# A change to a kernel

A Trainium2 kernel in raw Bass. Each change is traced through the code before it is run; then its result is given, and at the end why.

## The inputs

From the reference program:

~~~python
kernel_name = 'mk_seq_preln_d1_jaxref_r8_e315f4'
~~~

The reference program's inputs, by name, type and shape:

~~~text
L0_attn_x: float32 [1, 2048, 128]
L0_attn_W_in: float32 [576, 128]
L0_attn_dw_weight: float32 [256, 4]
L0_attn_dw_bias: float32 [256]
L0_attn_W_bc: float32 [4096, 256]
L0_attn_W_out: float32 [128, 256]
L0_attn_skip: float32 [256]
L0_attn_A_log: float32 [32, 32]
L0_attn_dt_bias: float32 [32]
L0_ffn_W1: float32 [512, 128]
L0_ffn_b1: float32 [512]
L0_ffn_W2: float32 [128, 512]
L0_ffn_b2: float32 [128]
L0_ffn_scale: float32 []
~~~

## The kernel

This version passes the check below. Parts that the changes do not touch are left out, as marked.

~~~python
from contextlib import ExitStack
import numpy as np
import concourse.bass as bass
from concourse import mybir
F32 = mybir.dt.float32
BF16 = mybir.dt.bfloat16
ALU = mybir.AluOpType
ACT = mybir.ActivationFunctionType
P = 128
T = 2048
DM = 128
DI = 256
NH = 32
NS = 32
DH = DI // NH
KC = 4
FF = 512
L = 32
TB = 256
NB = T // TB
CH = TB // L
G = NH // 4
GC = G * CH
HG = GC // 2
TT = T // P
NQ = 4
U = G * TB
LN_EPS = 1e-5
NORM_EPS = 1e-8
DT_MIN, DT_MAX, K_MAX = 1e-4, 0.1, 0.5
FG = 4
FT = T // FG
def mixer_kernel(nc, a):
    with ExitStack() as ctx:
        def sb(name, shape, dt=F32):
            return ctx.enter_context(nc.sbuf_tensor(name, shape, dt))
        def sem(name):
            return ctx.enter_context(nc.semaphore(name))
# ... lines 39 to 43 left out
        skip = sb("skip", [P, 2])
        dt_bias = sb("dt_bias", [P, NH])
        sel3 = sb("sel3", [3 * NH, NH * NS], BF16)
        coef = sb("coef", [P, NH * NS])
        a_ch = sb("a_ch", [P, G])
        band = sb("band", [P, 60])
        ident = sb("ident", [P, P])
        causal = sb("causal", [P, L])
        one = sb("one", [P, 1])
        a_exp = sb("a_exp", [P, NS])
        ln_stats = sb("ln_stats", [P, TT, 6])
        ln_mv = sb("ln_mv", [P, TT, 2])
        ln_rstd = sb("ln_rstd", [P, TT])
        xnT = sb("xnT", [P, T])
        x1 = xnT[:, :].rearrange("p (i d) -> p i d", d=DM)
        x4 = sb("x4", [P, TB])
        xt = sb("xt", [P, 2, DM])
        raw = sb("raw", [P, NQ, GC, L])
        x4b = sb("x4b", [3 * NH, TB], BF16)
        rt = sb("rt", [P, TB])
        rt3_all = sb("rt3", [P, NQ, TB], BF16)
        rt3 = rt3_all[0:3 * NH]
# ... lines 66 to 70 left out
        Z = sb("Z", [P, 2, GC, L + 1])
        S = sb("S", [P, 2, GC, L + 1])
        E = sb("E", [P, 2, GC, L])
        C = sb("C", [P, 2, GC, L])
        VR = sb("VR", [P, 2, TB + KC - 1])
        V = sb("V", [P, 2, TB])
        GS = sb("GS", [P, 2, TB])
        YG = sb("YG", [P, 2, TB])
        carry = sb("carry", [P, 2, G, DH])
        ub = sb("ub", [P, GC, L])
        vb = sb("vb", [P, 2, 2, G, 4 * DH])
        VT = YG[:, :, :].rearrange("p a (c l) -> p a c l", l=L)
        psi_end = rt3_all[:, 0:2, :].rearrange("p q t -> p (q t)").bitcast(F32).rearrange(
            "p (i k g c) -> p i k g c", i=2, k=2, g=G)
        rt_hi = VR[:, 0, KC - 1:].bitcast(BF16)[:, 0:TB]
        rt_mid = VR[:, 0, KC - 1:].bitcast(BF16)[:, TB:2 * TB]
        raw_flat = raw[:, :].rearrange("p q a l -> p q (a l)")
        kraw = [raw_flat[:, 1, 512 * gh:512 * gh + 512].rearrange("p (a m) -> p a m", m=4 * DH) for gh in range(2)]
        st_t, st_z, st_s = (raw_flat[:, 1, 1024 + 128 * i:1152 + 128 * i].rearrange(
            "p (k g d) -> p k g d", k=2, g=G) for i in range(3))
        conv = raw_flat[:, 1, 1408:1920].rearrange("p (h t) -> p h t", h=2)
# ... lines 92 to 94 left out
        GM = raw[:, 0]
        ET = raw[:, 0:2]
# ... lines 97 to 109 left out
        scale = wv[:, 1156:1157]
# ... lines 111 to 115 left out
        ps = ctx.enter_context(nc.psum_tensor("ps", [P, 8, 512], F32))
        psf = ps[:, :, :].rearrange("p b c -> p (b c)")
        def slot(gh):
            return psf[:, 1024 * gh:1024 * gh + 1024]
        def slot3(gh):
            return slot(gh).rearrange("p (a l) -> p a l", l=L)
# ... lines 122 to 141 left out
        gate_ready = sem("gate_ready")
        conv_step = sem("conv_step")
        tail_ready = sem("tail_ready")
        v_ready = sem("v_ready")
        vt_ready = sem("vt_ready")
        w_mm = sem("w_mm")
        sq_ready = sem("sq_ready")
        raw_ready = sem("raw_ready")
        nrm_mm = sem("nrm_mm")
        root = sem("root")
        rt_step = sem("rt_step")
        rt3_ready = sem("rt3_ready")
        r_mm = sem("r_mm")
        normed = sem("normed")
        ec = sem("ec")
        ec_pool = sem("ec_pool")
        et_ready = sem("et_ready")
        psi_ready = sem("psi_ready")
        ub_zero = sem("ub_zero")
        ub_ready = sem("ub_ready")
# ... lines 162 to 171 left out
        yg_step = sem("yg_step")
# ... lines 173 to 179 left out
        h_mm = sem("h_mm")
        h_ready = sem("h_ready")
        o_mm = sem("o_mm")
        o_step = sem("o_step")
        stored = sem("stored")
        REC = 2 * 2 * L
        EC = 22
        EC_OF = {(i, gh): i + 11 * gh for i in range(1, 12) for gh in range(2)}
        RT = 15
        ORDER = ((0, 0), (1, 0), (0, 1), (1, 1), (2, 0), (3, 0), (2, 1), (3, 1))
        SLOT = (3, 0, 1, 3, 0, 1, 0, 1)
        AFTER = (0, 0, 0, 1, 2, 3, 5, 6)
        PRO_XN = 2 * TT + 2 + 1
        PRO_EXP = 2 * TT + 2 + TT + 3
        PRO_PAR = PRO_EXP + 21
        PRO_SPLIT = PRO_PAR + 4
        PRO_ACT = 1 + 4 + 3 + 4
        FV_XN = 4 + TT
        block = ctx.enter_context(nc.Block())
        loads = [(w_in, a["w_in"]), (coef, a["sel"]), (a_ch, a["A_ch"]), (band, a["band"]), (ident, a["ident"]),
                 (causal, a["causal"]), (conv_w, a["conv_w"]), (conv_b, a["conv_b"]), (skip, a["skip"]),
                 (w_out, a["w_out"])]
        NLOAD = len(loads) + 7
        @block.sync
        def _(sp):
            sp.dma_start(xin, a["x"].rearrange("(i p) d -> p i d", p=P)).then_inc(x_loaded, 16)
            for dst, src in loads:
                full = dst[:, :] if len(dst.shape) == 2 else dst[:, :, :]
                sp.dma_start(full, src).then_inc(w_loaded, 16)
            sp.dma_start(dt_bias[:, :], a["dt_bias"].partition_broadcast(P)).then_inc(w_loaded, 16)
            for r in range(0, P, NH):
                sp.dma_start(a_exp[r:r + 32, :], a["A_log"]).then_inc(w_loaded, 16)
            for half in range(2):
                sp.dma_start(w_bc[:, half, :], a["w_bc"][half]).then_inc(w_loaded, 16)
            xtiles = a["x"].rearrange("(b i p) d -> b p i d", i=2, p=P)
            x4_dram = a["x4"]
            sp.wait_ge(pro_act, PRO_ACT)
            sp.dma_start(x4_dram, xT4).then_inc(x4_stored, 16)
            sp.wait_ge(x4_stored, 16)
            x4_blocks = x4_dram.rearrange("p (b t) -> b p t", t=TB)
            for k in range(3):
                if k == 0:
                    sp.wait_ge(pro, PRO_SPLIT)
                sp.dma_start(a["x4b"][NH * k:NH * k + NH, :], xsplit[k][0:NH, :]).then_inc(x4_stored, 16)
            sp.wait_ge(x4_stored, 64)
            x4b_blocks = a["x4b"].rearrange("p (b t) -> b p t", t=TB)
            def block_rows(b):
                sp.dma_start(x4[:, :], x4_blocks[b]).then_inc(x4_ready, 16)
                sp.dma_start(x4b[:, :], x4b_blocks[b]).then_inc(x4_ready, 16)
                sp.wait_ge(x_loaded, 16)
                sp.wait_ge(x1_ready, b + 1)
                sp.dma_start(xt[:, :, :], xtiles[b]).then_inc(xt_loaded, 16)
            block_rows(0)
            with sp.Fori(1, NB) as b:
                sp.wait_ge(x4_stored, 64)
                sp.wait_ge(rt_step, RT * b)
                block_rows(b)
            sp.wait_ge(w_mm, 8 * NB)
            sp.dma_start(w1, a["w1"]).then_inc(ffn_w, 16)
            sp.dma_start(w2, a["w2"]).then_inc(ffn_w, 16)
            sp.dma_start(b2b, a["b2"].partition_broadcast(P)).then_inc(ffn_w, 16)
            sp.dma_start(b1, a["b1"]).then_inc(ffn_w, 16)
            sp.dma_start(scale, a["scale"].partition_broadcast(P)).then_inc(ffn_w, 16)
            sp.wait_ge(fv, FV_XN)
            sp.dma_start(lt[0:1, :].rearrange("o (t d) -> o t d", d=DM), xn2[1:17, 0, :]).then_inc(lt_moved, 16)
            yd = a["y"].rearrange("(i p) d -> p i d", p=P)
            for f in range(FG):
                sp.wait_ge(o_step, 2 * (f + 1))
                sp.dma_start(yd[:, 4 * f:4 * f + 4, :], yout[:, 4 * f:4 * f + 4, :]).then_inc(stored, 16)
            sp.wait_ge(stored, 16 * FG)
        @block.tensor
        def _(pe):
            def d_rows(b):
                pe.wait_ge(x4_ready, 32 * b + 32)
                pe.wait_ge(normed, 8 * b)
                for gh in range(2):
                    for g4 in range(4):
                        g = 4 * gh + g4
                        mm = pe.matmul(slot(gh)[:, TB * g4:TB * g4 + TB], coef[:, P * g:P * g + P], x4[:, :],
                                       start=True, stop=True)
                    mm.then_inc(coef_mm, 1)
            def dt_rows(b):
                for gh in range(2):
                    pe.wait_ge(d_out, 2 * b + gh + 1)
                    for g4 in range(4):
                        g = 4 * gh + g4
                        mm = pe.matmul(slot(gh)[:, TB * g4:TB * g4 + TB], sel3[:, P * g:P * g + P], x4b[:, :],
                                       start=True, stop=True)
                    mm.then_inc(coef_mm, 1)
            def value_gate(b, k):
                if k or isinstance(b, int) and b == 0:
                    pe.wait_ge(gm_ready, 8 * b)
                else:
                    pe.wait_ge(normed, 8 * b - 4)
                for half in range(2):
                    col = DI * k + P * half
                    mm = pe.matmul(ps[:, 6 + k, TB * half:TB * half + TB], w_in[:, col:col + P],
                                   xnT[:, bass.ts(b, TB)], start=True, stop=True)
                mm.then_inc(val_mm, 1)
            def bc_and_scales(b, between):
                def products(k):
                    q, gh = k // 2, k % 2
                    if k >= 2:
                        pe.wait_ge(raw_ready, 8 * b + k - 1)
                    for g4 in range(4):
                        col = (q * G + 4 * gh + g4) * P
                        for half in range(2):
                            mm = pe.matmul(slot(gh)[:, TB * g4:TB * g4 + TB], w_bc[:, half, col:col + P],
                                           V[:, half, :], start=(half == 0), stop=(half == 1))
                    mm.then_inc(w_mm, 1)
                def sums(k):
                    q, gh = k // 2, k % 2
                    pe.wait_ge(sq_ready, 8 * b + k + 1)
                    if k == 0:
                        pe.wait_ge(yg_step, 3 * b)
                    for g4 in range(4):
                        g = 4 * gh + g4
                        mm = pe.matmul(ps[32 * q:32 * q + 32, 4, 0:TB], band[:, 28 - 4 * g:60 - 4 * g],
                                       sq[:, k % 2, TB * g4:TB * g4 + TB], start=(g == 0), stop=(g == G - 1))
                    mm.then_inc(nrm_mm, 1)
                def scale(k):
                    q, gh = ORDER[k]
                    if k in (0, 4):
                        pe.wait_ge(rt3_ready, 8 * b + k + 4)
                        pe.wait_ge(rt_step, RT * b + (8 if k == 0 else RT))
                    if k == 0:
                        pe.wait_ge(gate_ready, b + 1)
                    if k in (1, 2):
                        pe.wait_ge(raw_ready, 8 * b + 6 + k)
                    if AFTER[k]:
                        pe.wait_ge(normed, 8 * b + AFTER[k])
                    for g4 in range(4):
                        g = 4 * gh + g4
                        mm = pe.matmul(slot(SLOT[k])[:, TB * g4:TB * g4 + TB], sel3[:, P * g:P * g + P], rt3[:, q, :],
                                       start=True, stop=True)
                    mm.then_inc(r_mm, 1)
                pe.wait_ge(v_ready, 2 * b + 2)
                pe.wait_ge(coef_used, 10 * b + 10)
                for k in range(8):
                    products(k)
                    if k in between:
                        between[k]()
                    if k >= 1:
                        sums(k - 1)
                    if k == 6:
                        scale(0)
                scale(1)
                sums(7)
                for k in range(2, 8):
                    scale(k)
            def scores(b, gh, between={}):
                nxt = b + 2 if not isinstance(b, int) or b + 1 < NB else NB
                pe.wait_ge(ec, EC * b + 11 * gh + 11)
                pe.wait_ge(ec_pool, 6 * b + 3 * gh + 3)
                pe.wait_ge(kraw_ready, 2 * b + gh + 1)
                if gh == 0:
                    pe.wait_ge(normed, 8 * b + 4)
                    pe.wait_ge(x1_ready, b + 1)
                    pe.wait_ge(vr_ready, nxt)
                    pe.wait_ge(gate_ready, b + 1)
                else:
                    pe.wait_ge(gm_ready, 8 * b + 4)
                pe.sem_inc(begun, 1)
                for m in range(HG // 4):
                    if m in between:
                        between[m](b + 1)
                    for r in range(4):
                        for comp in range(2):
                            for j in range(4):
                                bank = (j + r) % 4
                                gc = HG * gh + (HG // 4) * bank + m
                                rows = slice(32 * j, 32 * j + 32)
                                mm = pe.matmul(ps[rows, 4 + bank, L * m:L * m + L], E[rows, comp, gc, :],
                                               C[rows, comp, gc, :], start=(comp == 0), stop=(comp == 1))
                mm.then_inc(g_mm, 1)
            def chunk_inputs(b, gh):
                pe.wait_ge(et_ready, 4 * b + 2 * gh + 2)
                pe.wait_ge(ub_ready, 32 * b + 32)
                if gh == 0:
                    pe.wait_ge(root, 2 * b + 2)
                else:
                    pe.wait_ge(gm_ready, 8 * b + 4)
                pe.sem_inc(begun, 1)
                for c in range(CH):
                    for comp in range(2):
                        for g4 in range(4):
                            gc = (4 * gh + g4) * CH + c
                            col = 4 * DH * (2 * c + comp)
                            mm = pe.matmul(ps[32 * g4:32 * g4 + 32, 4, col:col + 4 * DH], ET[:, comp, gc, :],
                                           ub[:, gc, :], start=True, stop=True)
                mm.then_inc(k_mm, 1)
            def outputs(b):
                pe.wait_ge(gm_ready, 8 * b + 8)
                for c in range(CH):
                    pe.wait_ge(vb_ready, 32 * b + 4 * c + 5)
                    for g in range(G):
                        gc = g * CH + c
                        out = ps[32 * (g % 4):32 * (g % 4) + 32, 4, (g // 4) * TB + c * L:(g // 4) * TB + c * L + L]
                        pe.matmul(out, ub[:, gc, :], GM[:, gc, :], start=True, stop=False)
                        pe.matmul(out, vb[:, c % 2, 0, g, :], C[:, 0, gc, :], start=False, stop=False)
                        mm = pe.matmul(out, vb[:, c % 2, 1, g, :], C[:, 1, gc, :], start=False, stop=True)
                    mm.then_inc(y_mm, 1)
            def projection(b):
                pe.wait_ge(yg_step, 3 * b + 3)
                for i in range(2):
                    for half in range(2):
                        mm = pe.matmul(ps[:, 5, DM * i:DM * i + DM], YG[:, half, P * i:P * i + P], w_out[:, half, :],
                                       start=(half == 0), stop=(half == 1))
                mm.then_inc(out_mm, 1)
            pe.wait_ge(w_loaded, 16 * NLOAD)
            for i in range(TT):
                pe.wait_ge(pro, PRO_XN + i)
                pe.transpose(psf[:, DM * i:DM * i + DM], xin[:, i, :], ident[:, :]).then_inc(pro_pe, 1)
            for i in range(TT):
                pe.wait_ge(pro_act, 1 + i // 4 + 1)
                mm = pe.matmul(psf[:, 2048 + 64 * i:2048 + 64 * i + 64], xnT[:, P * i:P * i + P],
                               w_in[:, 2 * DI:], start=True, stop=True)
            mm.then_inc(pro_pe, 1)
            pe.wait_ge(pro, PRO_PAR)
            for i in range(TT):
                mm = pe.transpose(psf[:, P * i:P * i + P], par[:, i].rearrange("p k h -> p (k h)"), ident[:, :])
            mm.then_inc(pro_pe, 1)
            pe.wait_ge(pro_act, PRO_ACT)
            def early(b):
                chunk_inputs(b, 0)
                value_gate(b + 1, 0)
            d_rows(0)
            dt_rows(0)
            value_gate(0, 0)
            bc_and_scales(0, {0: lambda: value_gate(0, 1)})
            early(0)
            with pe.Fori(1, NB - 1) as b:
                scores(b - 1, 0, {3: d_rows, 5: dt_rows})
                chunk_inputs(b - 1, 1)
                scores(b - 1, 1)
                outputs(b - 1)
                bc_and_scales(b, {0: lambda: value_gate(b, 1), 1: lambda: projection(b - 1)})
                early(b)
            scores(NB - 2, 0, {3: d_rows, 5: dt_rows})
            chunk_inputs(NB - 2, 1)
            scores(NB - 2, 1)
            outputs(NB - 2)
            bc_and_scales(NB - 1, {0: lambda: value_gate(NB - 1, 1), 1: lambda: projection(NB - 2)})
            chunk_inputs(NB - 1, 0)
            scores(NB - 1, 0)
            chunk_inputs(NB - 1, 1)
            scores(NB - 1, 1)
            outputs(NB - 1)
            projection(NB - 1)
            for i in range(TT):
                pe.wait_ge(fv, 4 + i + 1)
                pe.transpose(psf[:, DM * i:DM * i + DM], xn2[:, i, :], ident[:, :]).then_inc(fp, 1)
            pe.wait_ge(lt_moved, 16)
            pe.wait_ge(x1_ready, NB + 1)
            def token(t, lo=0, n=DM, step=1):
                return lt[0:1, (t - 1) * DM + lo:(t - 1) * DM + lo + (n - 1) * step + 1:step]
            for r in range(4):
                pe.matmul(ps[:, 4, DM * r:DM * r + DM], token(2 + 2 * r), token(1 + 2 * r), start=True, stop=True)
            for q in range(4):
                for r in range(4):
                    mm = pe.matmul(ps[:, 5, DM * q + 32 * r:DM * q + 32 * r + 32], token(10 + 2 * r),
                                   token(9 + 2 * r, q, 32, 4), start=True, stop=True)
            mm.then_inc(fp, 1)
            def hidden(f):
                for hb in range(4):
                    pe.wait_ge(fa, f + 2)
                    pe.wait_ge(fv, FV_XN + 3)
                    k = 4 * f + hb
                    if k >= 2:
                        pe.wait_ge(h_ready, k - 1)
                    pe.matmul(ps[:, 6 + k % 2, :], w1[:, P * hb:P * hb + P], xn2T[:, FT * f:FT * f + FT],
                              start=True, stop=True).then_inc(h_mm, 1)
            def back(f):
                pe.wait_ge(h_ready, 4 * f + 4)
                if f >= 2:
                    pe.wait_ge(o_step, 2 * f - 3)
                for i in range(4):
                    for hb in range(4):
                        mm = pe.matmul(ps[:, 4 + f % 2, DM * i:DM * i + DM], hT[:, f % 2, hb, P * i:P * i + P],
                                       w2[:, hb, :], start=(hb == 0), stop=(hb == 3))
                mm.then_inc(o_mm, 1)
            hidden(0)
            for f in range(FG):
# ... lines 463 to 466 left out
        def _(act):
            def d_copies(b):
                for gh in range(2):
                    act.wait_ge(coef_mm, 4 * b + gh + 1)
                    if gh == 0:
                        act.wait_ge(rec_a, REC * b)
                    act.activation(bt[:, HG * gh:HG * gh + HG, 1:], slot3(gh), ACT.Copy).then_inc(d_out, 1)
            def inverse_products(b):
                act.wait_ge(pd_ready, b + 1)
                act.activation(bt[:, :, 1:], pd[:, :, 1:], ACT.Ln).then_inc(ln_ready, 1)
                act.wait_ge(ln_ready, b + 1)
                act.activation(pi[:, :, 1:], bt[:, :, 1:], ACT.Exp, scale=-1.0).then_inc(pi_ready, 1)
            def values(b, gh, j):
                if gh == 0 and j == 0:
                    act.wait_ge(ub_zero, 1)
                    act.wait_ge(vt_ready, b + 1)
                for g4 in range(4):
                    gc = (4 * gh + g4) * CH
                    act.activation(ub[32 * j:32 * j + 32, gc:gc + CH, DH * j:DH * j + DH],
                                   VT[32 * g4:32 * g4 + 32, gh, :, DH * j:DH * j + DH],
                                   ACT.Copy).then_inc(ub_ready, 1)
            def values_out(b):
                act.wait_ge(val_mm, 2 * b + 1)
                act.wait_ge(tail_ready, b + 1)
                if not isinstance(b, int):
                    act.wait_ge(rt_step, RT * b)
                act.activation(VR[:, :, KC - 1:], ps[:, 6, :].rearrange("p (h t) -> p h t", h=2),
                               ACT.Copy).then_inc(vr_ready, 1)
            def front(b):
# ... lines 496 to 501 left out
                for k in range(8):
                    q, gh = k // 2, k % 2
                    act.wait_ge(w_mm, 8 * b + k + 1)
                    if k >= 2:
                        act.wait_ge(nrm_mm, 8 * b + k - 1)
                    if k == 2:
                        act.wait_ge(st_ready, 16 * b + 1)
                    act.activation(sq[:, k % 2, :], slot(gh), ACT.Square).then_inc(sq_ready, 1)
                    act.activation(raw[:, q, HG * gh:HG * gh + HG, :], slot3(gh), ACT.Copy).then_inc(raw_ready, 1)
                    if k == 0:
                        act.wait_ge(val_mm, 2 * b + 2)
                        act.wait_ge(yg_step, 3 * b)
                        act.activation(GS[:, :, :], ps[:, 7, :].rearrange("p (h t) -> p h t", h=2),
                                       ACT.Silu).then_inc(gate_ready, 1)
                    values(b, k // 4, k % 4)
                    if k == 3:
                        roots(b, 0)
                    if k == 5:
                        scale_moves(b, 0)
                roots(b, 1)
                scale_moves(b, 1)
            def roots(b, part):
                act.wait_ge(nrm_mm, 8 * b + 4 * part + 4)
                rows = slice(64 * part, 64 * part + 64)
                act.activation(rt[rows, :], ps[rows, 4, 0:TB], ACT.Sqrt).then_inc(root, 1)
            def scale_moves(b, part):
                for k, src in enumerate((rt_hi, rt_mid)):
                    act.wait_ge(rt_step, RT * b + 8 * part + (4, 6)[k] - part)
                    for q in (2 * part, 2 * part + 1):
                        act.activation(rt3[NH * k:NH * k + NH, q, :], src[NH * q:NH * q + NH, :],
                                       ACT.Copy).then_inc(rt3_ready, 1)
            def input_copy(b, gh):
                act.wait_ge(k_mm, 2 * b + gh + 1)
                act.wait_ge(ec, EC * b + 11 * gh + 11)
                act.activation(kraw[gh], ps[:, 4, :].rearrange("p (a m) -> p a m", m=4 * DH),
                               ACT.Copy).then_inc(kraw_ready, 1)
            def input_moves(b, gh):
                act.wait_ge(kraw_ready, 2 * b + gh + 1)
                for j in range(4):
                    for g4 in range(4):
                        act.activation(kin[32 * j:32 * j + 32, :, :, 4 * gh + g4, :].rearrange("p c k d -> p (c k) d"),
                                       kraw[gh][32 * g4:32 * g4 + 32, :, DH * j:DH * j + DH],
                                       ACT.Copy).then_inc(kin_ready, 1)
            def spread_states(b):
                for c in range(CH):
                    act.wait_ge(st_ready, 16 * b + 2 * c + 1)
                    if c >= 2:
                        act.wait_ge(y_mm, 8 * b + c - 1)
                    for j in range(4):
                        rows = slice(32 * j, 32 * j + 32)
                        act.activation(vb[rows, c % 2, :, :, DH * j:DH * j + DH], st[c][rows],
                                       ACT.Copy).then_inc(vb_ready, 1)
            act.wait_ge(pro, 2 * TT + 1)
            act.activation(ln_rstd[:, :], ln_mv[:, :, 1], ACT.Sqrt).then_inc(pro_act, 1)
            for k in range(4):
                act.wait_ge(pro_pe, 4 * k + 4)
# ... lines 558 to 583 left out
            act.wait_ge(fv, 2)
            act.activation(ln_rstd[:, :], ln_mv[:, :, 1], ACT.Sqrt).then_inc(fa, 1)
            for k in range(FG):
                act.wait_ge(fp, 4 * k + 4)
# ... lines 588 to 590 left out
                act.wait_ge(h_mm, k + 1)
                if hb == 0 and f >= 2:
                    act.wait_ge(o_mm, f - 1)
                act.activation(hT[:, f % 2, hb, :], ps[:, 6 + k % 2, :], ACT.Gelu,
                               bias=b1[:, hb:hb + 1]).then_inc(h_ready, 1)
        @block.gpsimd
        def _(pool):
            def sums(b, gh):
                r = slice(HG * gh, HG * gh + HG)
                pool.wait_ge(ec, EC * b + 11 * gh + 3)
                pool.tensor_tensor(E[:, 1, r], C[:, 0, r], E[:, 1, r], ALU.subtract).then_inc(ec_pool, 1)
                pool.wait_ge(ec, EC * b + 11 * gh + 5)
                pool.tensor_tensor(E[:, 0, r], E[:, 0, r], C[:, 1, r], ALU.subtract).then_inc(ec_pool, 1)
                pool.wait_ge(ec, EC * b + 11 * gh + 9)
                pool.tensor_tensor(C[:, 0, r], C[:, 0, r], pd[:, r, 0:L], ALU.add).then_inc(ec_pool, 1)
            def states(b):
                pool.wait_ge(kin_ready, 32 * b + 32)
                pool.wait_ge(psi_ready, 2 * b + 2)
                for c in range(CH):
                    pool.wait_ge(st_ready, 16 * b + 2 * c + 1)
                    pool.tensor_tensor(st_t[:, :], st[c][:, :], kin[:, c], ALU.add).then_inc(st_step, 1)
                    pool.wait_ge(st_step, 24 * b + 3 * c + 1)
                    for i, dst in enumerate((st_z, st_s)):
                        m = psi_end[:, i, :, :, c].unsqueeze(3).broadcast_to([P, 2, G, DH])
                        pool.tensor_tensor(dst[:, :], st_t[:, :], m, ALU.mult).then_inc(st_step, 1)
                    if c == CH - 1:
                        pool.wait_ge(vb_ready, 32 * b + 5)
                    for i, src in enumerate((st_z, st_s)):
                        pool.wait_ge(st_step, 24 * b + 3 * c + 2 + i)
                        pool.tensor_tensor(st[c + 1][:, i], src[:, 0], src[:, 1], ALU.add).then_inc(st_ready, 1)
            pool.memset(ub[:, :, :], 0.0).then_inc(ub_zero, 1)
            pool.memset(bt[:, :, 0:1], 0.0).then_inc(zeroed, 1)
            pool.memset(VR[:, :, 0:KC - 1], 0.0).then_inc(zeroed, 1)
            pool.memset(carry[:, :], 0.0).then_inc(st_ready, 1)
            pool.memset(vb[:, :], 0.0).then_inc(vb_ready, 1)
            pool.memset(Z[:, 0, :, 0:1], 1.0).then_inc(zeroed, 1)
            pool.memset(Z[:, 1, :, 0:1], 0.0).then_inc(zeroed, 1)
            pool.memset(S[:, 0, :, 0:1], 0.0).then_inc(zeroed, 1)
            pool.memset(S[:, 1, :, 0:1], 1.0).then_inc(zeroed, 1)
            pool.memset(one[:, :], 1.0).then_inc(zeroed, 1)
            pool.wait_ge(zeroed, 7)
            pool.wait_ge(pro_act, PRO_ACT)
            for gh in range(2):
                sums(0, gh)
            with pool.Fori(1, NB) as b:
                states(b - 1)
                for gh in range(2):
                    sums(b, gh)
            states(NB - 1)
        @block.vector
        def _(dve):
            def input_moves(b):
                dve.wait_ge(kraw_ready, 2 * b + 2)
                for j in range(4):
                    for g4 in range(4):
                        dve.tensor_copy(kin[32 * j:32 * j + 32, :, :, 4 + g4, :].rearrange("p c k d -> p (c k) d"),
                                        kraw[1][32 * g4:32 * g4 + 32, :, DH * j:DH * j + DH]).then_inc(kin_ready, 1)
            def coefficients(b, mask=lambda b: None):
                if not isinstance(b, int):
                    dve.wait_ge(ec_pool, 6 * b)
                dve.wait_ge(d_out, 2 * b + 2)
                dve.tensor_tensor_scan(pd[:, :, :].rearrange("p a l -> p (a l)"), bt[:, :, :].rearrange("p a l -> p (a l)"),
                                       one[:, 0:1].broadcast_to([P, GC * (L + 1)]), 1.0, ALU.mult, ALU.max
                                       ).then_inc(pd_ready, 1)
                dve.wait_ge(pd_ready, b + 1)
                for g in range(G):
                    r = slice(CH * g, CH * g + CH)
                    if g % 4 == 0:
                        dve.wait_ge(coef_mm, 4 * b + 3 + g // 4)
                    dve.scalar_tensor_tensor(out=alpha[:, r], in0=slot3(g // 4)[:, CH * (g % 4):CH * (g % 4) + CH],
                                             scalar=a_ch[:, g:g + 1], in1=pd[:, r, 0:L], op0=ALU.mult,
                                             op1=ALU.mult).then_inc(coef_used, 1)
                mask(b)
                dve.wait_ge(pi_ready, b + 1)
                dve.tensor_tensor(bt[:, :, 1:], pd[:, :, 1:], pi[:, :, 1:], ALU.mult).then_inc(newton, 1)
                dve.wait_ge(newton, 2 * b + 1)
                dve.scalar_tensor_tensor(out=pi[:, :, 1:], in0=bt[:, :, 1:], scalar=2.0, in1=pi[:, :, 1:],
                                         op0=ALU.subtract, op1=ALU.mult, reverse0=True).then_inc(newton, 1)
                dve.wait_ge(newton, 2 * b + 2)
                for gh in range(2):
                    r = slice(HG * gh, HG * gh + HG)
                    dve.tensor_tensor(bt[:, r, 1:], slot3(gh), pi[:, r, 1:], ALU.mult).then_inc(coef_used, 1)
            def recursion(b, between):
                dve.wait_ge(coef_used, 10 * b + 10)
                for k in range(L):
                    if k in between:
                        between[k](b)
                    for i, (coefs, src, dst) in enumerate(((alpha[:, :, k], S[:, :, :, k], Z),
                                                           (bt[:, :, k + 1], Z[:, :, :, k + 1], S))):
                        n = 4 * k + 2 * i
                        for gh in range(2):
                            r = slice(HG * gh, HG * gh + HG)
                            if n:
                                dve.wait_ge(rec_a, REC * b + n - 2 + gh + 1)
                            m = coefs[:, r].unsqueeze(1).broadcast_to([P, 2, HG])
                            dve.tensor_tensor(rec_t[:, gh], m, src[:, :, r], ALU.mult).then_inc(rec_m, 1)
                        for gh in range(2):
                            r = slice(HG * gh, HG * gh + HG)
                            dve.wait_ge(rec_m, REC * b + n + gh + 1)
                            dve.tensor_tensor(dst[:, :, r, k + 1], dst[:, :, r, k], rec_t[:, gh],
                                              ALU.add if i else ALU.subtract).then_inc(rec_a, 1)
# ... lines 692 to 706 left out
            def turn_values(b):
                dve.wait_ge(v_ready, 2 * b + 2)
                dve.transpose(VT[:, :].rearrange("p a b c -> p (a b c)"),
                              V[:, :, :].rearrange("p a b -> p (a b)")).then_inc(vt_ready, 1)
            def row_scales(b, part):
                dve.wait_ge(root, 2 * b + part + 1)
                rows = slice(64 * part, 64 * part + 64)
                n = RT * b + 8 * part
                dve.tensor_scalar(rt[rows, :], rt[rows, :], NORM_EPS, None, ALU.add).then_inc(rt_step, 1)
                dve.wait_ge(rt_step, n + 1)
                dve.reciprocal(rt[rows, :], rt[rows, :]).then_inc(rt_step, 1)
                dve.wait_ge(rt_step, n + 2)
                if part == 0:
                    dve.wait_ge(x4_ready, 32 * b + 32)
                    dve.tensor_tensor(rt[rows, :], rt[rows, :], x4[rows, :], ALU.mult).then_inc(rt_step, 1)
                    dve.wait_ge(rt_step, n + 3)
                    dve.wait_ge(tail_ready, b + 2)
                    dve.wait_ge(st_ready, 16 * b + 1)
                n += 3 - part
                dve.tensor_copy(rt_hi[rows], rt[rows, :]).then_inc(rt_step, 1)
                dve.wait_ge(rt_step, n + 1)
                dve.tensor_tensor(rt[rows, :], rt[rows, :], rt_hi[rows], ALU.subtract).then_inc(rt_step, 1)
                dve.wait_ge(rt_step, n + 2)
                dve.tensor_copy(rt_mid[rows], rt[rows, :]).then_inc(rt_step, 1)
                dve.wait_ge(rt_step, n + 3)
                for q in (2 * part, 2 * part + 1):
                    qr = slice(NH * q, NH * q + NH)
                    dve.tensor_tensor(rt3[2 * NH:3 * NH, q, :], rt[qr, :], rt_mid[qr], ALU.subtract).then_inc(rt_step, 1)
            def normed_slots(b, k0, k1):
                for k in range(k0, k1):
                    q, gh = ORDER[k]
                    r = slice(HG * gh, HG * gh + HG)
                    dve.wait_ge(r_mm, 8 * b + k + 1)
                    dve.tensor_tensor(raw[:, q, r], raw[:, q, r], slot3(SLOT[k]), ALU.mult).then_inc(normed, 1)
            def stepper(b, gh):
                def step(out, x, y, op=ALU.mult, after=0):
                    if after:
                        dve.wait_ge(ec, EC * b + EC_OF[after, gh])
                    dve.tensor_tensor(out, x, y, op).then_inc(ec, 1)
                return step
            def b_operand(b, gh):
                r = slice(HG * gh, HG * gh + HG)
                step, bz, bx = stepper(b, gh), raw[:, 0, r], raw[:, 1, r]
                if gh == 0:
                    dve.wait_ge(rec_a, REC * b + REC)
                dve.wait_ge(normed, 8 * b + 2 * gh + 2)
                step(bz, bz, pd[:, r, 0:L])
                step(C[:, 0, r], bx, Z[:, 0, r, 1:])
                step(E[:, 1, r], bz, S[:, 0, r, 0:L], after=1)
                step(C[:, 1, r], bx, Z[:, 1, r, 1:])
                step(E[:, 0, r], bz, S[:, 1, r, 0:L])
            def c_operand(b, gh):
                r = slice(HG * gh, HG * gh + HG)
                step, cz, cx = stepper(b, gh), raw[:, 2, r], raw[:, 3, r]
                p, q_, s_r, s_w = Z[:, 0, r, 1:], Z[:, 1, r, 1:], S[:, 0, r], S[:, 1, r]
                m = 6 * b + 3 * gh
                dve.wait_ge(normed, 8 * b + 2 * gh + 6)
                step(pd[:, r, 0:L], cx, s_r[:, :, 1:], after=1)
                step(cz, cz, pi[:, r, 1:])
                for comp in (1, 0):
                    dve.wait_ge(ec, EC * b + EC_OF[5, gh])
                    dve.wait_ge(ec_pool, m + 2 - comp)
                    dve.transpose(ET[:, comp, r].rearrange("p a l -> p (a l)"),
                                  E[:, comp, r].rearrange("p a l -> p (a l)")).then_inc(et_ready, 1)
                step(pi[:, r, 0:L], cx, s_w[:, :, 1:], after=7)
                step(C[:, 0, r], cz, p)
                step(C[:, 1, r], cz, q_)
                step(C[:, 1, r], C[:, 1, r], pi[:, r, 0:L], ALU.add, after=10)
                if gh == 1:
                    dve.wait_ge(st_ready, 16 * b + 1)
                    pe2 = psi_end[:, :].rearrange("p i k g c -> p i k (g c)")
                    dve.tensor_tensor(pe2[:, 0], Z[:, :, :, L], pi[:, :, L].unsqueeze(1).broadcast_to([P, 2, GC]),
                                      ALU.mult).then_inc(psi_ready, 1)
                    dve.tensor_copy(pe2[:, 1], S[:, :, :, L]).then_inc(psi_ready, 1)
            def operands(b):
                normed_slots(b, 0, 2)
                b_operand(b, 0)
                row_scales(b, 1)
                normed_slots(b, 2, 4)
                normed_slots(b, 4, 6)
                c_operand(b, 0)
                b_operand(b, 1)
                normed_slots(b, 6, 8)
                c_operand(b, 1)
            def mask_scores(b, gh):
                dve.wait_ge(g_mm, 2 * b + gh + 1)
                for i in range(4):
                    gc = HG * gh + 8 * i
                    dve.tensor_tensor(GM[:, gc:gc + 8, :], ps[:, 4 + i, 0:256].rearrange("p (a l) -> p a l", l=L),
                                      causal[:, :].unsqueeze(1).broadcast_to([P, 8, L]), ALU.mult).then_inc(gm_ready, 1)
            def gated(b):
                dve.wait_ge(y_mm, 8 * b + 8)
                for half in range(2):
                    dve.scalar_tensor_tensor(out=YG[:, half, :], in0=V[:, half, :], scalar=skip[:, half:half + 1],
                                             in1=ps[:, 4, TB * half:TB * half + TB], op0=ALU.mult,
                                             op1=ALU.add).then_inc(yg_step, 1)
                dve.wait_ge(yg_step, 3 * b + 2)
                dve.tensor_tensor(YG[:, :, :], YG[:, :, :], GS[:, :, :], ALU.mult).then_inc(yg_step, 1)
            def residual(b):
                dve.wait_ge(out_mm, b + 1)
                dve.wait_ge(xt_loaded, 16 * b + 16)
                dve.tensor_tensor(xnT[:, bass.ts(b, TB)], ps[:, 5, 0:TB], xt[:, :, :].rearrange("p i d -> p (i d)"),
                                  ALU.add).then_inc(x1_ready, 1)
            count = [0]
            def link(ins):
                count[0] += 1
                ins.then_inc(pro, 1)
                dve.wait_ge(pro, count[0])
# ... lines 815 to 866 left out
            assert count[0] == PRO_PAR, (count[0], PRO_PAR)
            dve.wait_ge(pro_act, PRO_ACT)
            link(dve.tensor_copy(xsplit[0][0:NH, :], xT4[0:NH, :]))
            link(dve.tensor_tensor(xres[0:NH, :], xT4[0:NH, :], xsplit[0][0:NH, :], ALU.subtract))
            link(dve.tensor_copy(xsplit[1][0:NH, :], xres[0:NH, :]))
            link(dve.tensor_tensor(xsplit[2][0:NH, :], xres[0:NH, :], xsplit[1][0:NH, :], ALU.subtract))
            dve.wait_ge(zeroed, 7)
            dve.tensor_copy(VR[:, :, 0:KC - 1], VR[:, :, 0:KC - 1]).then_inc(tail_ready, 1)
            dve.sem_inc(x1_ready, 1)
            own = {7: convolution, 25: turn_values, 31: lambda b: row_scales(b, 0)}
            last = {2: lambda b: input_moves(b - 1), 9: lambda b: mask_scores(b - 1, 1), 20: lambda b: gated(b - 1),
                    23: lambda b: residual(b - 1)}
            coefficients(0)
            recursion(0, own)
            operands(0)
            with dve.Fori(1, NB) as b:
                coefficients(b, lambda b: mask_scores(b - 1, 0))
                recursion(b, {**own, **last})
                operands(b)
            mask_scores(NB - 1, 0)
            input_moves(NB - 1)
# ... lines 888 to 917 left out
_SHAPES = {"x": (T, DM), "w_in": (DM, 2 * DI + 2 * NH), "w_bc": (2, P, NQ * NH * NS), "w_out": (P, 2, DM),
# ... lines 919 to 921 left out
def kernel(**inputs):
# ... lines 923 to 929 left out
    def halves(v):
        return v.reshape((2, P) + v.shape[1:]).swapaxes(0, 1)
# ... lines 932 to 948 left out
    for name, shape in _SHAPES.items():
# ... lines 950 to 952 left out
        args[name] = nc.dram_tensor(f"in_{name}", shape, F32, kind="ExternalInput").ap()
    args["x4"] = nc.dram_tensor("x4_scratch", (P, T), F32, kind="Internal").ap()
    args["x4b"] = nc.dram_tensor("x4b_scratch", (3 * NH, T), BF16, kind="Internal").ap()
    args["y"] = nc.dram_tensor("out_y", (T, DM), F32, kind="ExternalOutput").ap()
# ... lines 957 to 960 left out
~~~

## The check

Each version is built for the chip and then run in the instruction-level simulator with its race detector on. The run must end, and the outputs must be finite and agree with the reference within bounds. A version can fail by a data race, a semaphore race, a deadlock, NaN or inf, wrong values, a read of memory that it has not written, or a refusal by the build. The simulator fills memory that was never written with NaN and refuses most reads of bytes that still belong to an earlier tile.

## Change 1, to the kernel above

~~~diff
--- before.py
+++ after.py
@@ -50,6 +50,7 @@
         ident = sb("ident", [P, P])
         causal = sb("causal", [P, L])
         one = sb("one", [P, 1])
+        junk = sb("junk", [P, 1])
         a_exp = sb("a_exp", [P, NS])
         ln_stats = sb("ln_stats", [P, TT, 6])
         ln_mv = sb("ln_mv", [P, TT, 2])
@@ -79,7 +80,7 @@
         carry = sb("carry", [P, 2, G, DH])
         ub = sb("ub", [P, GC, L])
         vb = sb("vb", [P, 2, 2, G, 4 * DH])
-        VT = YG[:, :, :].rearrange("p a (c l) -> p a c l", l=L)
+        VT = E[:, 1, GC - 16:, :].rearrange("p (a c) l -> p a c l", a=2)
         psi_end = rt3_all[:, 0:2, :].rearrange("p q t -> p (q t)").bitcast(F32).rearrange(
             "p (i k g c) -> p i k g c", i=2, k=2, g=G)
         rt_hi = VR[:, 0, KC - 1:].bitcast(BF16)[:, 0:TB]
@@ -148,6 +149,7 @@
         sq_ready = sem("sq_ready")
         raw_ready = sem("raw_ready")
         nrm_mm = sem("nrm_mm")
+        preload = sem("preload")
         root = sem("root")
         rt_step = sem("rt_step")
         rt3_ready = sem("rt3_ready")
@@ -186,9 +188,9 @@
         EC = 22
         EC_OF = {(i, gh): i + 11 * gh for i in range(1, 12) for gh in range(2)}
         RT = 15
-        ORDER = ((0, 0), (1, 0), (0, 1), (1, 1), (2, 0), (3, 0), (2, 1), (3, 1))
-        SLOT = (3, 0, 1, 3, 0, 1, 0, 1)
-        AFTER = (0, 0, 0, 1, 2, 3, 5, 6)
+        ORDER = tuple((q, gh) for gh in range(2) for q in range(4))
+        SLOT = (3, 0, 1, 0, 1, 0, 1, 0)
+        AFTER = (0, 0, 0, 2, 3, 4, 5, 6)
         PRO_XN = 2 * TT + 2 + 1
         PRO_EXP = 2 * TT + 2 + TT + 3
         PRO_PAR = PRO_EXP + 21
@@ -270,12 +272,28 @@
                 if k or isinstance(b, int) and b == 0:
                     pe.wait_ge(gm_ready, 8 * b)
                 else:
-                    pe.wait_ge(normed, 8 * b - 4)
+                    pe.wait_ge(normed, 8 * b - 7)
                 for half in range(2):
                     col = DI * k + P * half
                     mm = pe.matmul(ps[:, 6 + k, TB * half:TB * half + TB], w_in[:, col:col + P],
                                    xnT[:, bass.ts(b, TB)], start=True, stop=True)
                 mm.then_inc(val_mm, 1)
+            def scale(b, k):
+                q, gh = ORDER[k]
+                if k in (0, 2):
+                    pe.wait_ge(rt3_ready, 8 * b + 2 * k + 4)
+                    pe.wait_ge(rt_step, RT * b + (8 if k == 0 else RT))
+                if k == 0:
+                    pe.wait_ge(gate_ready, b + 1)
+                if k in (1, 2):
+                    pe.wait_ge(raw_ready, 8 * b + 6 + k)
+                if AFTER[k]:
+                    pe.wait_ge(normed, 8 * b + AFTER[k])
+                for g4 in range(4):
+                    g = 4 * gh + g4
+                    mm = pe.matmul(slot(SLOT[k])[:, TB * g4:TB * g4 + TB], sel3[:, P * g:P * g + P], rt3[:, q, :],
+                                   start=True, stop=True)
+                mm.then_inc(r_mm, 1)
             def bc_and_scales(b, between):
                 def products(k):
                     q, gh = k // 2, k % 2
@@ -297,22 +315,6 @@
                         mm = pe.matmul(ps[32 * q:32 * q + 32, 4, 0:TB], band[:, 28 - 4 * g:60 - 4 * g],
                                        sq[:, k % 2, TB * g4:TB * g4 + TB], start=(g == 0), stop=(g == G - 1))
                     mm.then_inc(nrm_mm, 1)
-                def scale(k):
-                    q, gh = ORDER[k]
-                    if k in (0, 4):
-                        pe.wait_ge(rt3_ready, 8 * b + k + 4)
-                        pe.wait_ge(rt_step, RT * b + (8 if k == 0 else RT))
-                    if k == 0:
-                        pe.wait_ge(gate_ready, b + 1)
-                    if k in (1, 2):
-                        pe.wait_ge(raw_ready, 8 * b + 6 + k)
-                    if AFTER[k]:
-                        pe.wait_ge(normed, 8 * b + AFTER[k])
-                    for g4 in range(4):
-                        g = 4 * gh + g4
-                        mm = pe.matmul(slot(SLOT[k])[:, TB * g4:TB * g4 + TB], sel3[:, P * g:P * g + P], rt3[:, q, :],
-                                       start=True, stop=True)
-                    mm.then_inc(r_mm, 1)
                 pe.wait_ge(v_ready, 2 * b + 2)
                 pe.wait_ge(coef_used, 10 * b + 10)
                 for k in range(8):
@@ -322,18 +324,18 @@
                     if k >= 1:
                         sums(k - 1)
                     if k == 6:
-                        scale(0)
-                scale(1)
+                        scale(b, 0)
+                scale(b, 1)
                 sums(7)
-                for k in range(2, 8):
-                    scale(k)
+                for k in range(2, 4):
+                    scale(b, k)
             def scores(b, gh, between={}):
                 nxt = b + 2 if not isinstance(b, int) or b + 1 < NB else NB
                 pe.wait_ge(ec, EC * b + 11 * gh + 11)
                 pe.wait_ge(ec_pool, 6 * b + 3 * gh + 3)
                 pe.wait_ge(kraw_ready, 2 * b + gh + 1)
                 if gh == 0:
-                    pe.wait_ge(normed, 8 * b + 4)
+                    pe.wait_ge(normed, 8 * b + 1)
                     pe.wait_ge(x1_ready, b + 1)
                     pe.wait_ge(vr_ready, nxt)
                     pe.wait_ge(gate_ready, b + 1)
@@ -402,26 +404,33 @@
             pe.wait_ge(pro_act, PRO_ACT)
             def early(b):
                 chunk_inputs(b, 0)
+                for k in range(4, 6):
+                    scale(b, k)
                 value_gate(b + 1, 0)
+            def last_scales(b):
+                for k in range(6, 8):
+                    scale(b - 1, k)
             d_rows(0)
             dt_rows(0)
             value_gate(0, 0)
             bc_and_scales(0, {0: lambda: value_gate(0, 1)})
             early(0)
             with pe.Fori(1, NB - 1) as b:
-                scores(b - 1, 0, {3: d_rows, 5: dt_rows})
+                scores(b - 1, 0, {2: last_scales, 4: d_rows, 6: dt_rows})
                 chunk_inputs(b - 1, 1)
                 scores(b - 1, 1)
                 outputs(b - 1)
                 bc_and_scales(b, {0: lambda: value_gate(b, 1), 1: lambda: projection(b - 1)})
                 early(b)
-            scores(NB - 2, 0, {3: d_rows, 5: dt_rows})
+            scores(NB - 2, 0, {2: last_scales, 4: d_rows, 6: dt_rows})
             chunk_inputs(NB - 2, 1)
             scores(NB - 2, 1)
             outputs(NB - 2)
             bc_and_scales(NB - 1, {0: lambda: value_gate(NB - 1, 1), 1: lambda: projection(NB - 2)})
             chunk_inputs(NB - 1, 0)
-            scores(NB - 1, 0)
+            for k in range(4, 6):
+                scale(NB - 1, k)
+            scores(NB - 1, 0, {2: last_scales})
             chunk_inputs(NB - 1, 1)
             scores(NB - 1, 1)
             outputs(NB - 1)
@@ -508,6 +517,8 @@
                         act.wait_ge(st_ready, 16 * b + 1)
                     act.activation(sq[:, k % 2, :], slot(gh), ACT.Square).then_inc(sq_ready, 1)
                     act.activation(raw[:, q, HG * gh:HG * gh + HG, :], slot3(gh), ACT.Copy).then_inc(raw_ready, 1)
+                    if k == 1:
+                        act.activation(junk[:, :], one[:, :], ACT.Sqrt).then_inc(preload, 1)
                     if k == 0:
                         act.wait_ge(val_mm, 2 * b + 2)
                         act.wait_ge(yg_step, 3 * b)
@@ -543,6 +554,7 @@
                                        kraw[gh][32 * g4:32 * g4 + 32, :, DH * j:DH * j + DH],
                                        ACT.Copy).then_inc(kin_ready, 1)
             def spread_states(b):
+                act.activation(junk[:, :], one[:, :], ACT.Silu).then_inc(preload, 1)
                 for c in range(CH):
                     act.wait_ge(st_ready, 16 * b + 2 * c + 1)
                     if c >= 2:
@@ -597,7 +609,7 @@
         def _(pool):
             def sums(b, gh):
                 r = slice(HG * gh, HG * gh + HG)
-                pool.wait_ge(ec, EC * b + 11 * gh + 3)
+                pool.wait_ge(ec, EC * b + 11 * gh + 4)
                 pool.tensor_tensor(E[:, 1, r], C[:, 0, r], E[:, 1, r], ALU.subtract).then_inc(ec_pool, 1)
                 pool.wait_ge(ec, EC * b + 11 * gh + 5)
                 pool.tensor_tensor(E[:, 0, r], E[:, 0, r], C[:, 1, r], ALU.subtract).then_inc(ec_pool, 1)
@@ -746,29 +758,37 @@
                 return step
             def b_operand(b, gh):
                 r = slice(HG * gh, HG * gh + HG)
+                if gh == 1:
+                    dve.wait_ge(ub_ready, 32 * b + 32)
                 step, bz, bx = stepper(b, gh), raw[:, 0, r], raw[:, 1, r]
                 if gh == 0:
                     dve.wait_ge(rec_a, REC * b + REC)
-                dve.wait_ge(normed, 8 * b + 2 * gh + 2)
+                normed_slots(b, 4 * gh, 4 * gh + 1)
+                dve.wait_ge(normed, 8 * b + 4 * gh + 1)
                 step(bz, bz, pd[:, r, 0:L])
+                step(E[:, 1, r], bz, S[:, 0, r, 0:L], after=1)
+                step(E[:, 0, r], bz, S[:, 1, r, 0:L])
+                normed_slots(b, 4 * gh + 1, 4 * gh + 2)
+                dve.wait_ge(normed, 8 * b + 4 * gh + 2)
                 step(C[:, 0, r], bx, Z[:, 0, r, 1:])
-                step(E[:, 1, r], bz, S[:, 0, r, 0:L], after=1)
                 step(C[:, 1, r], bx, Z[:, 1, r, 1:])
-                step(E[:, 0, r], bz, S[:, 1, r, 0:L])
+            def turn_b(b, gh):
+                r = slice(HG * gh, HG * gh + HG)
+                for comp in (1, 0):
+                    dve.wait_ge(ec, EC * b + EC_OF[5, gh])
+                    dve.wait_ge(ec_pool, 6 * b + 3 * gh + 2 - comp)
+                    dve.transpose(ET[:, comp, r].rearrange("p a l -> p (a l)"),
+                                  E[:, comp, r].rearrange("p a l -> p (a l)")).then_inc(et_ready, 1)
             def c_operand(b, gh):
                 r = slice(HG * gh, HG * gh + HG)
                 step, cz, cx = stepper(b, gh), raw[:, 2, r], raw[:, 3, r]
                 p, q_, s_r, s_w = Z[:, 0, r, 1:], Z[:, 1, r, 1:], S[:, 0, r], S[:, 1, r]
-                m = 6 * b + 3 * gh
-                dve.wait_ge(normed, 8 * b + 2 * gh + 6)
+                normed_slots(b, 4 * gh + 2, 4 * gh + 4)
+                dve.wait_ge(normed, 8 * b + 4 * gh + 4)
                 step(pd[:, r, 0:L], cx, s_r[:, :, 1:], after=1)
                 step(cz, cz, pi[:, r, 1:])
-                for comp in (1, 0):
-                    dve.wait_ge(ec, EC * b + EC_OF[5, gh])
-                    dve.wait_ge(ec_pool, m + 2 - comp)
-                    dve.transpose(ET[:, comp, r].rearrange("p a l -> p (a l)"),
-                                  E[:, comp, r].rearrange("p a l -> p (a l)")).then_inc(et_ready, 1)
                 step(pi[:, r, 0:L], cx, s_w[:, :, 1:], after=7)
+                dve.wait_ge(ec_pool, 6 * b + 3 * gh + 2)
                 step(C[:, 0, r], cz, p)
                 step(C[:, 1, r], cz, q_)
                 step(C[:, 1, r], C[:, 1, r], pi[:, r, 0:L], ALU.add, after=10)
@@ -779,15 +799,13 @@
                                       ALU.mult).then_inc(psi_ready, 1)
                     dve.tensor_copy(pe2[:, 1], S[:, :, :, L]).then_inc(psi_ready, 1)
             def operands(b):
-                normed_slots(b, 0, 2)
                 b_operand(b, 0)
                 row_scales(b, 1)
-                normed_slots(b, 2, 4)
-                normed_slots(b, 4, 6)
+                turn_b(b, 0)
                 c_operand(b, 0)
                 b_operand(b, 1)
-                normed_slots(b, 6, 8)
                 c_operand(b, 1)
+                turn_b(b, 1)
             def mask_scores(b, gh):
                 dve.wait_ge(g_mm, 2 * b + gh + 1)
                 for i in range(4):
@@ -873,9 +891,9 @@
             dve.wait_ge(zeroed, 7)
             dve.tensor_copy(VR[:, :, 0:KC - 1], VR[:, :, 0:KC - 1]).then_inc(tail_ready, 1)
             dve.sem_inc(x1_ready, 1)
-            own = {7: convolution, 25: turn_values, 31: lambda b: row_scales(b, 0)}
+            own = {7: convolution, 24: turn_values, 31: lambda b: row_scales(b, 0)}
             last = {2: lambda b: input_moves(b - 1), 9: lambda b: mask_scores(b - 1, 1), 20: lambda b: gated(b - 1),
-                    23: lambda b: residual(b - 1)}
+                    30: lambda b: residual(b - 1)}
             coefficients(0)
             recursion(0, own)
             operands(0)
~~~

### Trace

1. Hunks in order.
- `junk` [P,1] is added.
- `VT` moves from `YG` to `E[:, 1, 48:64, :]`.
- Semaphore `preload` is added.
- `ORDER`, `SLOT` and `AFTER` change (PSUM slots 0, 1, 3; `raw`, `rt3`).
- `value_gate` waits `normed` 8b-7. `scale` is lifted out, and its scale-row wait moves to k in (0, 2).
- `bc_and_scales` issues k=0..3, `early` issues 4 and 5, and `last_scales` issues 6 and 7 inside `scores(b,0)` at m=2. `d_rows`/`dt_rows` move to m=4/6. `scores` waits `normed` 8b+1.
- ACT gains two `junk` activations.
- Pool's first sum waits `ec` +4.
- `b_operand`, `turn_b`, `c_operand` and `operands` are reordered.
- `turn_values` moves to step 24 and `residual` to step 30.

2. `junk`/`one`. ACT reads `one` at front(0), k=1, after `w_mm` 2. PE's products wait `coef_used` 10, and the prologue on DVE has `dve.wait_ge(zeroed, 7)`. Seven increments target `zeroed` (bt, VR, Z, Z, S, S, one), so `one` is written. `junk` is written by ACT alone and read by nobody. The ScalarE queue is strict FIFO, and cross-engine waits lie between its writes. Operands are SBUF and legal. Growth is a few bytes.

3. New VT, shape. `E` is [P,2,64,32]; 16 rows of 32 give 512 elements, equal to V's 2*256. Splitting (a c) with a=2 gives [P,2,8,32], as before, and it is contiguous.

4. VT, overwriting E. Could `turn_values(b)` at step 24 hit E while it is still read? Readers are `scores(b-1,1)`, the transposes in `turn_b(b-1,1)` and Pool's sum. `mask_scores(b-1,1)` at step 9 waits `g_mm` 2b, so scores is done. It followed `chunk_inputs(b-1,1)`, which waits `et_ready` 4b, and itself waited `ec_pool` 6b. Closed for b=1, 4 and 7; at b=0 no block has used E.

5. VT, being overwritten. `b_operand(b,1)` writes `E[:,1,32:64]`. Can ACT still be reading VT? `values` makes 8 calls of 4 increments, so 32 per block; `dve.wait_ge(ub_ready, 32 * b + 32)` covers all. `b_operand(b,0)` touches only rows 0..31. Could that wait hang? The last values call follows raw copy k=7, needing products(7) and hence `raw_ready` 8b+6. PE reaches it after scale(0), whose scales come from part 0 at step 31. None of this needs `b_operand(b,1)`. Whether another left-out alias shares these E bytes is not visible.

6. Scale order. k=0..3 are gh 0, q 0..3; k=4..7 are gh 1. Slots are 3,0,1,0,1,0,1,0. Previous users: k=3 after k=1 (normed 2), k=4 after 2 (3), k=5 after 3 (4), k=6 after 4 (5), k=7 after 5 (6). `AFTER` equals these. k=1 waits `raw_ready` +7, freeing slot 0; k=2 waits +8, freeing slot 1. sums(6) precedes scale(1) and sums(7) precedes scale(2), so the squares have also read their slots.

7. Scale rows. q=2 first occurs at k=2, which waits `rt3_ready` 8b+8 and `rt_step` 15b+15. k=0 waits 4 and 8. Part 1 needs `root` 2b+2, hence sums(7), which PE issues before scale(2). DVE first needs r_mm 8b+2 in `b_operand(b,0)`, and scale(1) precedes sums(7). No cycle.

8. PSUM elsewhere. Only k=0 uses banks 6/7, so `normed` 8b+1 suffices for both `value_gate(b+1,0)` and `scores(b,0)`. `vr_ready` and `gate_ready` guard ACT's reads. Bank 5: residual(b-1) now comes at step 30, but `scores(b,0)` waits `x1_ready` b+1, that is 1 initial plus b residuals. `projection(b-1)` needs no later DVE step, so `out_mm` arrives. The old order residual-before-turn protected YG, which VT no longer touches.

9. `last_scales`. `between[m](b + 1)` passes one block ahead and the helper subtracts one. For `scores(0,0)` it scales block 0; in the tail `scores(7,0)` passes 8 and scales 7. m runs 0..7, so 2, 4 and 6 exist. At m=4 `d_rows(b+1)` waits `normed` 8b+8; k=6,7 have been issued, and DVE reaches them without needing the rest of scores. `dt_rows` at 6 follows `d_out`. The scales write banks 0..3, apart from scores' banks 4..7, and each score group is closed at an m boundary.

10. `scores(b,0)` entry. `ec` +11 needs `c_operand(b,0)`, hence r_mm 8b+4, issued in `bc_and_scales`. `chunk_inputs(b,0)` needs `turn_b(b,0)`, which needs only r_mm 8b+2 plus row scales. scale(4) and scale(5) wait normed 3 and 4, produced by `c_operand(b,0)`. `b_operand(b,1)` then consumes both, releasing 6 and 7. The order is acyclic.

11. Step numbers. 1 is bz, 2 E1, 3 E0, 4 C0, 5 C1, 6 pd, 7 cz, 8 pi, 9 C0, 10 C1, 11 the add. Pool's first sum needs 2 and 4: waits 4. Its second needs 3 and 5: waits 5. Its third needs 6 and 9: waits 9. Steps 9 and 10 overwrite C, and the added `ec_pool` +2 wait puts Pool's two reads before them. Step 6 overwrites pd after step 1; step 8 overwrites pi after step 7.

12. ET over raw. `turn_b` waits for step 5, so bz and bx reads are over, and for `ec_pool` +1 and +2 for E1 and E0. For gh 1 it now runs last. Pool's st scratch lies in raw q=1, rows 32..43; `states(b)` waits `kin_ready` 32b+32, behind `kraw_ready` 2b+2, `k_mm` and `et_ready` 4b+4. The conv scratch of the next block follows `input_moves` at step 2, with the same wait. `kraw[0]` lies over gh 0's ET and waits `k_mm` and `ec` 11.

13. `psi_end` over rt3 q 0..1. It is written after `normed_slots(b,6,8)`, so after r_mm 8b+8. All scale reads are finished. It also waits `st_ready` 16b+1 for the previous states. The rewrite of rt3 in the next block waits `st_ready`, as printed in `row_scales`.

14. x rows. `block_rows(b)` loads xt after `x1_ready` b+1, now at step 30. x4 is issued before that wait, so `row_scales(b,0)` at 31 is fed. V is produced partly in unseen lines. PE's products wait `v_ready` before projection, so V cannot depend on `out_mm` or this residual without hanging the earlier version too.

15. Weighing. No printed wait is short and no cycle appears. The riskiest access is VT inside E, closed before by the `g_mm` wait of `mask_scores(b-1,1)` and after by `ub_ready` 32b+32. The residual risk is an unseen alias of those E rows, or an unseen ACT order. The forecast is that the version passes.

Verdict before the run: it passes the check (chance of passing: 80 in 100).

### Result

The version passed the check.

## Why change 1 passed

A near version failed with a data race:

~~~text
RaceCondition: Single-core race (core 0)
READ(YG) without proper synchronization with prior op WRITE(YG) which is DVE instruction #651, but this READ is only synchronized with DVE instructions through #618.
Prior Instruction I-5975 : DVE StreamTranspose wait:S[v_ready]>=R[DVE_tmp_5279] out=[dt.float32@YG_set:[[512, 128], [1, 512]]] in=[dt.float32@V_set:[[512, 128], [1, 512]]]  update:S[vt_ready]++1
[cut]
~~~

From that version to this one:

~~~diff
--- before.py
+++ after.py
@@ -81,5 +81,5 @@
         ub = sb("ub", [P, GC, L])
         vb = sb("vb", [P, 2, 2, G, 4 * DH])
-        VT = YG[:, :, :].rearrange("p a (c l) -> p a c l", l=L)
+        VT = E[:, 1, GC - 16:, :].rearrange("p (a c) l -> p a c l", a=2)
         psi_end = rt3_all[:, 0:2, :].rearrange("p q t -> p (q t)").bitcast(F32).rearrange(
             "p (i k g c) -> p i k g c", i=2, k=2, g=G)
@@ -759,4 +759,6 @@
             def b_operand(b, gh):
                 r = slice(HG * gh, HG * gh + HG)
+                if gh == 1:
+                    dve.wait_ge(ub_ready, 32 * b + 32)
                 step, bz, bx = stepper(b, gh), raw[:, 0, r], raw[:, 1, r]
                 if gh == 0:
~~~

The change runs `turn_values` at step 24 and `residual` at step 30, so PE's `projection(b-1)`, which reads `YG[:, half, P * i:P * i + P]`, may read YG after DVE has transposed V into `VT`. Its only wait is `yg_step` 3b+3 for its own block, which orders it after `gated` but not against a later transpose.

The near version still had `VT = YG[:, :, :]...`. Its message names a READ of YG that is not ordered with the prior DVE StreamTranspose, which waits `v_ready`, writes YG and increments `vt_ready`. The reader is cut off, but the numbers name it: DVE #651 is 33 instructions after #618, which is the 32 instructions of recursion steps 20 to 23 and then the transpose. So the reader waited for the last instruction of `gated`, as `projection` does. Previously `residual(b-1)` at step 23 waited `out_mm` b before `turn_values` at step 25, and that protected YG.

Here `VT = E[:, 1, GC - 16:, :]` takes the transpose out of YG. Those rows of E are free by then: `mask_scores(b-1,1)` at step 9 waits `g_mm` 2b, and those scores followed `chunk_inputs(b-1,1)` and `ec_pool` 6b. On the other side, `dve.wait_ge(ub_ready, 32 * b + 32)` in `b_operand(b,1)` holds the next write of rows 32 to 63 until ACT's 32 copies out of VT are complete.

The rule comes from the message and the code: a read and a write of the same bytes on two engines need a semaphore path between them.

On a chip. No chip run of this version is shown, and a pass in the simulator leaves that open.

The trace in hindsight. The forecast was right. Steps 4 and 5 decided it, with step 8's remark that the old residual-before-turn order protected YG.

In step 4, "at b=0 no block has used E" leaves the prologue's left-out aliases unchecked, a doubt that steps 5 and 15 state.

Step 14 is sound although the lines that make V are partly left out: in both versions PE waits `v_ready` 2b+2 before it issues `projection(b-1)`, so a V that needed `out_mm` b would hang either one. The result settles the alias doubt for the simulator only.

To carry over. When a scratch view shares a buffer that another engine reads and the order of the steps around it changes, look for the wait that ordered that reader before the scratch write; after moving the view, check both the last readers of the new bytes and the next writer.
